# A change to a kernel

A Trainium2 kernel in raw Bass. Each change is traced through the code before it is run; then its result is given, and at the end why.

## The kernel

This version passes the check below.

~~~python
from contextlib import ExitStack
import concourse.bass as bass
from concourse import mybir
F32 = mybir.dt.float32
I32 = mybir.dt.int32
U32 = mybir.dt.uint32
ALU = mybir.AluOpType
ACT = mybir.ActivationFunctionType
P = 128
Q = 32
QUADS = P // Q
SLOTS = 32
GROUP = 4
BANKS = 2
PASSES = ((0, 16), (16, 28))
def chunks(g0, g1):
    return (g1 - g0) // QUADS
def pair_place(f, g):
    chunk0 = 0
    for g0, g1 in PASSES:
        if g < g1:
            return SLOTS * ((g - g0) // chunks(g0, g1)) + f, chunk0 + (g - g0) % chunks(g0, g1)
        chunk0 += chunks(g0, g1)
def dlrm_tower(nc, dense, ids, tables, w1_dense, w1_pairs, w2, vectors, out):
    B, D = dense.shape
    F = len(tables) + 1
    TILES = B // P
    N1, N2 = w1_dense.shape[2], w2.shape[2]
    C1, C2 = N1 // P, N2 // P
    FIRST, SECOND = PASSES
    CF, CS = chunks(*FIRST), chunks(*SECOND)
    WIDE = QUADS * (FIRST[1] - FIRST[0])
    GROUPS = [range(k, min(k + GROUP, F)) for k in range(0, F, GROUP)]
    NG = len(GROUPS)
    UNITS = 4
    UQ = Q // UNITS
    FIRST_GROUPS = FIRST[1] // GROUP
    LAST = TILES - 1
    assert C1 == 4 and C2 == 2 and D == P and NG == 7
    with ExitStack() as ctx:
        def sb(name, shape, dt=F32):
            return ctx.enter_context(nc.sbuf_tensor(name, shape, dt))
        def ps(name, shape):
            return ctx.enter_context(nc.psum_tensor(name, shape, F32))
        def sem(name):
            return ctx.enter_context(nc.semaphore(name))
        ids_sb = sb("ids_sb", [P, TILES, F - 1], I32)
        dense_sb = sb("dense_sb", [P, TILES, D])
        rows = sb("rows", [P, TILES, F - 1, D])
        cols = sb("cols", [P, TILES, P, SLOTS])
        pairs = sb("pairs", [P, TILES, CF + CS, P])
        identity = sb("identity", [P, P])
        w1d = sb("w1d", [P, 2, N1])
        w1ds = sb("w1ds", [P, N1])
        w1p = sb("w1p", [P, CF + CS, N1])
        w2s = sb("w2s", [P, C1, N2])
        vec = sb("vec", [P, C1 + C2 + C2])
        h1 = sb("h1", [P, C1, P])
        h2 = sb("h2", [P, C2, P])
        y = sb("y", [1, B])
        b1, b2, w3 = vec[:, 0:C1], vec[:, C1:C1 + C2], vec[:, C1 + C2:C1 + 2 * C2]
        y_tiles = y[:, :].rearrange("o (q k t) -> o t k q", k=QUADS, t=TILES)
        turned = ps("turned", [P, BANKS, GROUP, P])
        gram = ps("gram", [P, Q * WIDE])
        layer_ps = ps("layer_ps", [P, 2, 4 * P])
        h1_ps = [layer_ps[:, n // 2, n % 2 * P:(n % 2 + 1) * P] for n in range(C1)]
        h2_ps = [layer_ps[:, m, 2 * P:3 * P] for m in range(C2)]
        y_ps = layer_ps[0:1, 0, 3 * P:4 * P]
        ids_landed = sem("ids_landed")
        dense_landed = sem("dense_landed")
        gathered = [[sem(f"gathered{t}_{k}") for k in range(NG)] for t in range(TILES)]
        w1d_landed = sem("w1d_landed")
        w1p_landed = sem("w1p_landed")
        w2_landed = sem("w2_landed")
        vec_landed = sem("vec_landed")
        identity_zeroed = sem("identity_zeroed")
        identity_ready = sem("identity_ready")
        cols_zeroed = sem("cols_zeroed")
        w1d_summed = sem("w1d_summed")
        group_turned = [sem(f"group_turned{b}") for b in range(BANKS)]
        group_copied = [sem(f"group_copied{b}") for b in range(BANKS)]
        unit_done = sem("unit_done")
        unit_moved = [sem(f"unit_moved_{e}") for e in ("act", "dve")]
        first_done = sem("first_done")
        first_moved = [sem(f"first_moved_{e}") for e in ("act", "dve")]
        second_done = [sem(f"second_done_half{h}") for h in range(2)]
        second_moved = [sem(f"second_moved_{e}") for e in ("act", "dve")]
        h1_done = [sem(f"h1_done_{e}") for e in ("act", "dve")]
        h1_relued = [sem(f"h1_relued_{e}") for e in ("act", "dve")]
        h2_done = [sem(f"h2_done_{e}") for e in ("act", "dve")]
        h2_relued = [sem(f"h2_relued_{e}") for e in ("act", "dve")]
        y_done = sem("y_done")
        y_copied = sem("y_copied")
        y_stored = sem("y_stored")
        def bank(t, k):
            return (t * NG + k) % BANKS
        def uses(t, k, b):
            return (t * NG + k + BANKS - 1 - b) // BANKS
        block = ctx.enter_context(nc.Block())
        @block.sync
        def _(sp):
            sp.dma_start(ids_sb[:], ids.rearrange("(p t) f -> p t f", t=TILES)).then_inc(ids_landed, 16)
            sp.dma_start(dense_sb[:], dense.rearrange("(p t) d -> p t d", t=TILES)).then_inc(dense_landed, 16)
            sp.wait_ge(y_copied, TILES)
            sp.dma_start(out.rearrange("b o -> o b"), y[:]).then_inc(y_stored, 16)
            sp.wait_ge(y_stored, 16)
        @block.gpsimd
        def _(pool):
            pool.memset(identity[:], 0.0).then_inc(identity_zeroed, 1)
            pool.wait_ge(identity_zeroed, 1)
            pool.affine_select(out=identity[:], in_=identity[:], compare_op=ALU.not_equal, fill=1.0, base=0,
                               pattern=[[-1, P]], channel_multiplier=1).then_inc(identity_ready, 1)
            pool.wait_ge(ids_landed, 16)
            for t in range(TILES):
                for k in range(NG):
                    for f in GROUPS[k]:
                        if f > 0:
                            pool.indirect_dma_start(
                                rows[:, t, f - 1, :], None, tables[f - 1], bass.IndirectOffsetOnAxis(
                                    ap=ids_sb[:, t, f - 1:f].bitcast(U32), axis=0)
                            ).then_inc(gathered[t][k], 16)
        @block.tensor
        def _(pe):
            def transposes(t, k):
                b = bank(t, k)
                if t == 0 and k == 0:
                    pe.wait_ge(dense_landed, 16)
                pe.wait_ge(gathered[t][k], 16 * (len(GROUPS[k]) - (k == 0)))
                if uses(t, k, b) > 0:
                    pe.wait_ge(group_copied[b], uses(t, k, b))
                for n, f in enumerate(GROUPS[k]):
                    row = dense_sb[:, t, :] if f == 0 else rows[:, t, f - 1, :]
                    last = pe.transpose(turned[:, b, n, :], row, identity[:])
                last.then_inc(group_turned[b], 1)
            def wait_for_cols(t, groups):
                for b in range(BANKS):
                    pe.wait_ge(group_copied[b], uses(t, groups, b))
            def gram_of(t, q, slot, g0, g1):
                four = cols[:, t, QUADS * q:QUADS * (q + 1), :]
                return pe.matmul(gram[:, slot:slot + QUADS * (g1 - g0)], four.rearrange("d k f -> d (k f)"),
                                 four[:, :, g0:g1], start=True, stop=True)
            def gram_units(t, u0, u1):
                for u in range(u0, u1):
                    if UNITS * t + u >= 2:
                        for moved in unit_moved:
                            pe.wait_ge(moved, UNITS * t + u - 1)
                    for q in range(u * UQ, (u + 1) * UQ):
                        last = gram_of(t, q, q % (2 * UQ) * P, 0, SECOND[1])
                    last.then_inc(unit_done, 1)
            def gram_first(t):
                wait_for_cols(t, FIRST_GROUPS)
                for moved in unit_moved:
                    pe.wait_ge(moved, UNITS * t)
                for q in range(Q):
                    last = gram_of(t, q, q * WIDE, *FIRST)
                last.then_inc(first_done, 1)
            def gram_second(t):
                wait_for_cols(t, NG)
                for moved in first_moved:
                    pe.wait_ge(moved, 1)
                for half in range(2):
                    for q in range(half * Q // 2, (half + 1) * Q // 2):
                        last = gram_of(t, q, q * WIDE, SECOND[1] - FIRST[1], SECOND[1])
                    last.then_inc(second_done[half], 1)
            def layer1(n, weights, rhs, start=False, stop=False):
                return pe.matmul(h1_ps[n], weights[:, n * P:(n + 1) * P], rhs,
                                 start=start and n % 2 == 0, stop=stop, skip_group_check=True)
            def layer1_dense(t):
                pe.wait_ge(w1d_summed, 1)
                if t > 0:
                    pe.wait_ge(y_copied, t)
                for n in range(C1):
                    layer1(n, w1ds, cols[:, t, :, 0].rearrange("d (q k) -> d k q", k=QUADS), start=True)
            def layer1_pairs(t, c0, c1):
                pe.wait_ge(w1p_landed, 16)
                for c in range(c0, c1):
                    for n in range(C1):
                        last = layer1(n, w1p[:, c, :], pairs[:, t, c, :], stop=(c == CF + CS - 1))
                        if c == CF + CS - 1 and n % 2 == 1:
                            last.then_inc(h1_done[n // 2], 1)
            def layer2(t):
                pe.wait_ge(w2_landed, 16)
                for m in range(C2):
                    for n in range(C1):
                        if m == 0 and n % 2 == 0:
                            pe.wait_ge(h1_relued[n // 2], t + 1)
                        last = pe.matmul(h2_ps[m], w2s[:, n, m * P:(m + 1) * P], h1[:, n, :],
                                         start=(n == 0), stop=(n == C1 - 1))
                    last.then_inc(h2_done[m], 1)
            def layer3(t):
                pe.wait_ge(vec_landed, 16)
                for m in range(C2):
                    pe.wait_ge(h2_relued[m], t + 1)
                    last = pe.matmul(y_ps, w3[:, m:m + 1], h2[:, m, :], start=(m == 0), stop=(m == C2 - 1))
                last.then_inc(y_done, 1)
            pe.wait_ge(identity_ready, 1)
            for t in range(TILES):
                for k in range(NG):
                    s = t - 1
                    if s >= 0 and k == 0:
                        wait_for_cols(s, NG)
                        gram_units(s, 0, 2)
                    if s >= 0 and k == 1:
                        gram_units(s, 2, 4)
                        layer1_dense(s)
                    if s >= 0 and k == 2:
                        for moved in unit_moved:
                            pe.wait_ge(moved, UNITS * (s + 1))
                        layer1_pairs(s, 0, CF)
                    if s >= 0 and k == 3:
                        layer1_pairs(s, CF, CF + CS)
                    if s >= 0 and k == 4:
                        layer2(s)
                    if t == LAST and k == 4:
                        gram_first(t)
                    if s >= 0 and k == 5:
                        layer3(s)
                    transposes(t, k)
            gram_second(LAST)
            layer1_dense(LAST)
            layer1_pairs(LAST, 0, CF)
            for moved in second_moved:
                pe.wait_ge(moved, 1)
            layer1_pairs(LAST, CF, CF + CS)
            layer2(LAST)
            layer3(LAST)
        def copy_group(eng, copy, t, k):
            b = bank(t, k)
            eng.wait_ge(group_turned[b], uses(t, k, b) + 1)
            f0, n = GROUPS[k][0], len(GROUPS[k])
            copy(cols[:, t, :, f0:f0 + n].rearrange("d b f -> d f b"),
                 turned[:, b, 0:n, :]).then_inc(group_copied[b], 1)
        def move(copy, t, e, q0, q1, products, g0, g1, c0):
            n = chunks(g0, g1)
            for quad in (2 * e, 2 * e + 1):
                for j in range(QUADS):
                    last = copy(pairs[Q * j:Q * (j + 1), t, c0:c0 + n, Q * quad + q0:Q * quad + q1],
                                products[Q * quad:Q * (quad + 1), :, quad, n * j:n * (j + 1)]
                                .rearrange("f q c -> f c q"))
            return last
        def move_units(eng, copy, t, e, u0, u1):
            for u in range(u0, u1):
                eng.wait_ge(unit_done, UNITS * t + u + 1)
                unit = gram[:, u % 2 * UQ * P:(u % 2 + 1) * UQ * P].rearrange("f (q n) -> f q n", n=P)
                unit = unit[:, :, 0:QUADS * SECOND[1]].rearrange("f q (k g) -> f q k g", k=QUADS)
                q0, q1 = u * UQ, (u + 1) * UQ
                move(copy, t, e, q0, q1, unit[:, :, :, 0:FIRST[1]], *FIRST, 0)
                move(copy, t, e, q0, q1, unit[:, :, :, FIRST[1]:SECOND[1]], *SECOND, CF).then_inc(unit_moved[e], 1)
        def move_first(eng, copy, t, e):
            eng.wait_ge(first_done, 1)
            products = gram[:, :].rearrange("f (q k g) -> f q k g", k=QUADS, g=FIRST[1])
            move(copy, t, e, 0, Q, products, *FIRST, 0).then_inc(first_moved[e], 1)
        def move_second(eng, copy, t, e):
            products = gram[:, :].rearrange("f (q k g) -> f q k g", k=QUADS, g=FIRST[1])
            products = products[:, :, :, FIRST[1] - (SECOND[1] - SECOND[0]):]
            for half in range(2):
                eng.wait_ge(second_done[half], 1)
                q0, q1 = half * Q // 2, (half + 1) * Q // 2
                last = move(copy, t, e, q0, q1, products[:, q0:q1], *SECOND, CF)
            last.then_inc(second_moved[e], 1)
        @block.scalar
        def _(act):
            def relu_h1(t):
                act.wait_ge(h1_done[0], t + 1)
                for n in range(2):
                    last = act.activation(h1[:, n, :], h1_ps[n], ACT.Relu, bias=b1[:, n:n + 1])
                last.then_inc(h1_relued[0], 1)
            def relu_h2(t):
                act.wait_ge(h2_done[0], t + 1)
                act.activation(h2[:, 0, :], h2_ps[0], ACT.Relu, bias=b2[:, 0:1]).then_inc(h2_relued[0], 1)
            act.wait_ge(ids_landed, 16)
            act.dma_start(w1d[:], w1_dense).then_inc(w1d_landed, 16)
            act.dma_start(w1p[:], w1_pairs).then_inc(w1p_landed, 16)
            act.dma_start(vec[:], vectors).then_inc(vec_landed, 16)
            act.dma_start(w2s[:], w2).then_inc(w2_landed, 16)
            act.wait_ge(vec_landed, 16)
            act.wait_ge(cols_zeroed, 1)
            for t in range(TILES):
                for k in range(NG):
                    s = t - 1
                    if s >= 0 and k == 0:
                        move_units(act, act.copy, s, 0, 0, 2)
                    if s >= 0 and k == 1:
                        move_units(act, act.copy, s, 0, 2, 4)
                    if s >= 0 and k == 4:
                        relu_h1(s)
                        relu_h2(s)
                    if t == LAST and k == 4:
                        move_first(act, act.copy, t, 0)
                    if bank(t, k) == 0:
                        copy_group(act, act.copy, t, k)
            move_second(act, act.copy, LAST, 0)
            relu_h1(LAST)
            relu_h2(LAST)
        @block.vector
        def _(dve):
            def relu_h1(t):
                dve.wait_ge(h1_done[1], t + 1)
                for n in range(2, C1):
                    last = dve.tensor_scalar(h1[:, n, :], h1_ps[n], b1[:, n:n + 1], 0.0, ALU.add, ALU.max)
                last.then_inc(h1_relued[1], 1)
            def relu_h2(t):
                dve.wait_ge(h2_done[1], t + 1)
                dve.tensor_scalar(h2[:, 1, :], h2_ps[1], b2[:, 1:2], 0.0, ALU.add, ALU.max).then_inc(h2_relued[1], 1)
            def copy_y(t):
                dve.wait_ge(y_done, t + 1)
                dve.tensor_copy(y_tiles[:, t, :, :],
                                y_ps.rearrange("o (k q) -> o k q", k=QUADS)).then_inc(y_copied, 1)
            for t in range(LAST):
                dve.memset(cols[:, t, :, F:SLOTS], 0.0)
            dve.memset(cols[:, LAST, :, FIRST[1]:SLOTS], 0.0).then_inc(cols_zeroed, 1)
            dve.wait_ge(w1d_landed, 16)
            dve.tensor_tensor(w1ds[:], w1d[:, 0, :], w1d[:, 1, :], ALU.add).then_inc(w1d_summed, 1)
            dve.wait_ge(vec_landed, 16)
            dve.wait_ge(cols_zeroed, 1)
            for t in range(TILES):
                for k in range(NG):
                    s = t - 1
                    if s >= 0 and k == 0:
                        move_units(dve, dve.tensor_copy, s, 1, 0, 2)
                    if s >= 0 and k == 1:
                        move_units(dve, dve.tensor_copy, s, 1, 2, 4)
                    if s >= 0 and k == 4:
                        relu_h1(s)
                        relu_h2(s)
                    if t == LAST and k == 4:
                        move_first(dve, dve.tensor_copy, t, 1)
                    if s >= 0 and k == 5:
                        copy_y(s)
                    if bank(t, k) == 1:
                        copy_group(dve, dve.tensor_copy, t, k)
            move_second(dve, dve.tensor_copy, LAST, 1)
            relu_h1(LAST)
            relu_h2(LAST)
            copy_y(LAST)
def kernel(**inputs):
    import numpy as np
    import concourse.bacc as bacc
    from concourse.bass_utils import run_bass_kernel_spmd
    a = {k: np.ascontiguousarray(v) for k, v in inputs.items()}
    dense, ids = a["r_dense_features"], a["ids"]
    tables = [a[f"tbl_{n}"] for n in range(ids.shape[1])]
    w1, w2, w3 = a["W_top1"], a["W_top2"], a["W_top3"]
    D, F, N1 = dense.shape[1], len(tables) + 1, w1.shape[1]
    w1_dense = np.ascontiguousarray(np.stack([w1[:D], w1[-D:]], axis=1))
    w1_pairs = np.zeros((P, sum(chunks(*p) for p in PASSES), N1), w1.dtype)
    row = D
    for f in range(F):
        for g in range(f + 1, F):
            w1_pairs[pair_place(f, g)] = w1[row]
            row += 1
    arrays = {
        "dense": dense, "ids": ids,
        **{f"table{n}": t for n, t in enumerate(tables)},
        "w1_dense": w1_dense, "w1_pairs": w1_pairs,
        "w2": np.ascontiguousarray(w2.reshape(N1 // P, P, -1).transpose(1, 0, 2)),
        "vectors": np.concatenate([v.reshape(-1, P).T for v in (a["b_top1"], a["b_top2"], w3)], axis=1),
    }
    nc = bacc.Bacc("TRN2", target_bir_lowering=False, num_devices=1)
    ap = {k: nc.dram_tensor(k, v.shape, mybir.dt.from_np(v.dtype), kind="ExternalInput").ap()
          for k, v in arrays.items()}
    out = nc.dram_tensor("out", (dense.shape[0], 1), F32, kind="ExternalOutput").ap()
    dlrm_tower(nc, ap["dense"], ap["ids"], [ap[f"table{n}"] for n in range(len(tables))],
               ap["w1_dense"], ap["w1_pairs"], ap["w2"], ap["vectors"], out)
    arrays = {k: np.ascontiguousarray(v) for k, v in arrays.items()}
    return run_bass_kernel_spmd(nc, [arrays], core_ids=[0]).results[0]["out"]
~~~

## The check

Each version is built for the chip and then run in the instruction-level simulator with its race detector on. The run must end, and the outputs must be finite and agree with the reference within bounds. A version can fail by a data race, a semaphore race, a deadlock, NaN or inf, wrong values, a read of memory that it has not written, or a refusal by the build. The simulator fills memory that was never written with NaN and refuses most reads of bytes that still belong to an earlier tile.

## Change 1, to the kernel above

~~~diff
--- before.py
+++ after.py
@@ -2,6 +2,8 @@
 import concourse.bass as bass
 from concourse import mybir
 F32 = mybir.dt.float32
+BF16 = mybir.dt.bfloat16
+F16 = mybir.dt.float16
 I32 = mybir.dt.int32
 U32 = mybir.dt.uint32
 ALU = mybir.AluOpType
@@ -11,6 +13,8 @@
 QUADS = P // Q
 SLOTS = 32
 GROUP = 4
+RESIDENT = 4
+PARTS = 3
 BANKS = 2
 PASSES = ((0, 16), (16, 28))
 def chunks(g0, g1):
@@ -21,22 +25,25 @@
         if g < g1:
             return SLOTS * ((g - g0) // chunks(g0, g1)) + f, chunk0 + (g - g0) % chunks(g0, g1)
         chunk0 += chunks(g0, g1)
-def dlrm_tower(nc, dense, ids, tables, w1_dense, w1_pairs, w2, vectors, out):
+def dlrm_tower(nc, dense, ids, small, tables, w1_dense, w1_pairs, w2, vectors, out):
     B, D = dense.shape
-    F = len(tables) + 1
+    F = len(small) + 1 + len(tables)
     TILES = B // P
     N1, N2 = w1_dense.shape[2], w2.shape[2]
     C1, C2 = N1 // P, N2 // P
     FIRST, SECOND = PASSES
     CF, CS = chunks(*FIRST), chunks(*SECOND)
     WIDE = QUADS * (FIRST[1] - FIRST[0])
-    GROUPS = [range(k, min(k + GROUP, F)) for k in range(0, F, GROUP)]
+    GROUPS = [range(g, min(g + GROUP, F)) for g in range(RESIDENT, F, GROUP)]
     NG = len(GROUPS)
     UNITS = 4
     UQ = Q // UNITS
-    FIRST_GROUPS = FIRST[1] // GROUP
+    FIRST_GROUPS = -(-(FIRST[1] - RESIDENT) // GROUP)
     LAST = TILES - 1
-    assert C1 == 4 and C2 == 2 and D == P and NG == 7
+    V = small[0].shape[0]
+    VP = next(p for p in range(P, 0, -1) if V % p == 0)
+    VC = V // VP
+    assert C1 == 4 and C2 == 2 and D == P and NG >= 6 and TILES * P == 512 and V <= 2048
     with ExitStack() as ctx:
         def sb(name, shape, dt=F32):
             return ctx.enter_context(nc.sbuf_tensor(name, shape, dt))
@@ -46,10 +53,19 @@
             return ctx.enter_context(nc.semaphore(name))
         ids_sb = sb("ids_sb", [P, TILES, F - 1], I32)
         dense_sb = sb("dense_sb", [P, TILES, D])
-        rows = sb("rows", [P, TILES, F - 1, D])
+        rows = sb("rows", [P, TILES, len(tables), D])
         cols = sb("cols", [P, TILES, P, SLOTS])
-        pairs = sb("pairs", [P, TILES, CF + CS, P])
+        pairs = sb("pairs", [P, 2, CF + CS, P])
         identity = sb("identity", [P, P])
+        table = sb("table", [VP, RESIDENT, VC, D])
+        residue = sb("residue", [VP, VC, D])
+        parts = sb("parts", [VP, 2, PARTS, VC, D], BF16)
+        onehot = sb("onehot", [VP, 2, VC, TILES * P], BF16)
+        small_ids = sb("small_ids", [P, TILES, RESIDENT], F16)
+        all_ids = sb("all_ids", [VP, 2, TILES * P], F16)
+        identity16 = sb("identity16", [P, P], F16)
+        row_index = sb("row_index", [VP, VC], I32)
+        row_number = sb("row_number", [VP, VC])
         w1d = sb("w1d", [P, 2, N1])
         w1ds = sb("w1ds", [P, N1])
         w1p = sb("w1p", [P, CF + CS, N1])
@@ -63,11 +79,26 @@
         turned = ps("turned", [P, BANKS, GROUP, P])
         gram = ps("gram", [P, Q * WIDE])
         layer_ps = ps("layer_ps", [P, 2, 4 * P])
+        ids_ps = [gram[0:VP, j * TILES * P:(j + 1) * TILES * P] for j in range(2)]
+        found_ps = [gram[:, (2 + j) * TILES * P:(3 + j) * TILES * P] for j in range(2)]
         h1_ps = [layer_ps[:, n // 2, n % 2 * P:(n % 2 + 1) * P] for n in range(C1)]
         h2_ps = [layer_ps[:, m, 2 * P:3 * P] for m in range(C2)]
         y_ps = layer_ps[0:1, 0, 3 * P:4 * P]
         ids_landed = sem("ids_landed")
         dense_landed = sem("dense_landed")
+        table_landed = [sem(f"table_landed{j}") for j in range(RESIDENT)]
+        row_index_ready = sem("row_index_ready")
+        lookup_ready = sem("lookup_ready")
+        row_number_ready = sem("row_number_ready")
+        ids_spread = sem("ids_spread")
+        ids_copied = sem("ids_copied")
+        onehot_ready = sem("onehot_ready")
+        high_ready = sem("high_ready")
+        residue_ready = sem("residue_ready")
+        middle_ready = sem("middle_ready")
+        low_ready = sem("low_ready")
+        found = sem("found")
+        found_copied = sem("found_copied")
         gathered = [[sem(f"gathered{t}_{k}") for k in range(NG)] for t in range(TILES)]
         w1d_landed = sem("w1d_landed")
         w1p_landed = sem("w1p_landed")
@@ -101,6 +132,12 @@
         def _(sp):
             sp.dma_start(ids_sb[:], ids.rearrange("(p t) f -> p t f", t=TILES)).then_inc(ids_landed, 16)
             sp.dma_start(dense_sb[:], dense.rearrange("(p t) d -> p t d", t=TILES)).then_inc(dense_landed, 16)
+            for j in range(RESIDENT):
+                sp.dma_start(table[:, j], small[j].rearrange("(p c) d -> p c d", c=VC)).then_inc(table_landed[j], 16)
+            sp.dma_start(w1d[:], w1_dense).then_inc(w1d_landed, 16)
+            sp.dma_start(vec[:], vectors).then_inc(vec_landed, 16)
+            sp.dma_start(w1p[:], w1_pairs).then_inc(w1p_landed, 16)
+            sp.dma_start(w2s[:], w2).then_inc(w2_landed, 16)
             sp.wait_ge(y_copied, TILES)
             sp.dma_start(out.rearrange("b o -> o b"), y[:]).then_inc(y_stored, 16)
             sp.wait_ge(y_stored, 16)
@@ -110,13 +147,15 @@
             pool.wait_ge(identity_zeroed, 1)
             pool.affine_select(out=identity[:], in_=identity[:], compare_op=ALU.not_equal, fill=1.0, base=0,
                                pattern=[[-1, P]], channel_multiplier=1).then_inc(identity_ready, 1)
+            pool.iota(row_index[:], pattern=[[1, VC]], base=0, channel_multiplier=VC).then_inc(row_index_ready, 1)
             pool.wait_ge(ids_landed, 16)
             for t in range(TILES):
                 for k in range(NG):
                     for f in GROUPS[k]:
-                        if f > 0:
+                        n = f - RESIDENT - 1
+                        if n >= 0:
                             pool.indirect_dma_start(
-                                rows[:, t, f - 1, :], None, tables[f - 1], bass.IndirectOffsetOnAxis(
+                                rows[:, t, n, :], None, tables[n], bass.IndirectOffsetOnAxis(
                                     ap=ids_sb[:, t, f - 1:f].bitcast(U32), axis=0)
                             ).then_inc(gathered[t][k], 16)
         @block.tensor
@@ -129,9 +168,29 @@
                 if uses(t, k, b) > 0:
                     pe.wait_ge(group_copied[b], uses(t, k, b))
                 for n, f in enumerate(GROUPS[k]):
-                    row = dense_sb[:, t, :] if f == 0 else rows[:, t, f - 1, :]
+                    row = dense_sb[:, t, :] if f == RESIDENT else rows[:, t, f - RESIDENT - 1, :]
                     last = pe.transpose(turned[:, b, n, :], row, identity[:])
                 last.then_inc(group_turned[b], 1)
+            def spread_ids(j):
+                if j == 0:
+                    pe.wait_ge(lookup_ready, 1)
+                if j >= 2:
+                    pe.wait_ge(ids_copied, j - 1)
+                for t in range(TILES):
+                    last = pe.matmul(ids_ps[j % 2][:, t * P:(t + 1) * P],
+                                     small_ids[:, t, j:j + 1].to_broadcast([P, VP]), identity16[:],
+                                     start=True, stop=True)
+                last.then_inc(ids_spread, 1)
+            def look_up(j):
+                pe.wait_ge(onehot_ready, j + 1)
+                if j >= 2:
+                    pe.wait_ge(found_copied, j - 1)
+                for part, ready in enumerate((high_ready, middle_ready, low_ready)):
+                    pe.wait_ge(ready, j + 1)
+                    for c in range(VC):
+                        last = pe.matmul(found_ps[j % 2], parts[:, j % 2, part, c, :], onehot[:, j % 2, c, :],
+                                         start=(part == 0 and c == 0), stop=(part == PARTS - 1 and c == VC - 1))
+                last.then_inc(found, 1)
             def wait_for_cols(t, groups):
                 for b in range(BANKS):
                     pe.wait_ge(group_copied[b], uses(t, groups, b))
@@ -170,12 +229,12 @@
                 if t > 0:
                     pe.wait_ge(y_copied, t)
                 for n in range(C1):
-                    layer1(n, w1ds, cols[:, t, :, 0].rearrange("d (q k) -> d k q", k=QUADS), start=True)
+                    layer1(n, w1ds, cols[:, t, :, RESIDENT].rearrange("d (q k) -> d k q", k=QUADS), start=True)
             def layer1_pairs(t, c0, c1):
                 pe.wait_ge(w1p_landed, 16)
                 for c in range(c0, c1):
                     for n in range(C1):
-                        last = layer1(n, w1p[:, c, :], pairs[:, t, c, :], stop=(c == CF + CS - 1))
+                        last = layer1(n, w1p[:, c, :], pairs[:, t % 2, c, :], stop=(c == CF + CS - 1))
                         if c == CF + CS - 1 and n % 2 == 1:
                             last.then_inc(h1_done[n // 2], 1)
             def layer2(t):
@@ -193,11 +252,19 @@
                     pe.wait_ge(h2_relued[m], t + 1)
                     last = pe.matmul(y_ps, w3[:, m:m + 1], h2[:, m, :], start=(m == 0), stop=(m == C2 - 1))
                 last.then_inc(y_done, 1)
+            spread_ids(0)
+            spread_ids(1)
+            pe.wait_ge(cols_zeroed, 1)
             pe.wait_ge(identity_ready, 1)
             for t in range(TILES):
                 for k in range(NG):
+                    if t == 0 and k < RESIDENT:
+                        look_up(k)
+                        if k + 2 < RESIDENT:
+                            spread_ids(k + 2)
                     s = t - 1
                     if s >= 0 and k == 0:
+                        pe.wait_ge(found_copied, RESIDENT)
                         wait_for_cols(s, NG)
                         gram_units(s, 0, 2)
                     if s >= 0 and k == 1:
@@ -234,7 +301,7 @@
             n = chunks(g0, g1)
             for quad in (2 * e, 2 * e + 1):
                 for j in range(QUADS):
-                    last = copy(pairs[Q * j:Q * (j + 1), t, c0:c0 + n, Q * quad + q0:Q * quad + q1],
+                    last = copy(pairs[Q * j:Q * (j + 1), t % 2, c0:c0 + n, Q * quad + q0:Q * quad + q1],
                                 products[Q * quad:Q * (quad + 1), :, quad, n * j:n * (j + 1)]
                                 .rearrange("f q c -> f c q"))
             return last
@@ -261,6 +328,7 @@
         @block.scalar
         def _(act):
             def relu_h1(t):
+                act.wait_ge(vec_landed, 16)
                 act.wait_ge(h1_done[0], t + 1)
                 for n in range(2):
                     last = act.activation(h1[:, n, :], h1_ps[n], ACT.Relu, bias=b1[:, n:n + 1])
@@ -268,15 +336,32 @@
             def relu_h2(t):
                 act.wait_ge(h2_done[0], t + 1)
                 act.activation(h2[:, 0, :], h2_ps[0], ACT.Relu, bias=b2[:, 0:1]).then_inc(h2_relued[0], 1)
-            act.wait_ge(ids_landed, 16)
-            act.dma_start(w1d[:], w1_dense).then_inc(w1d_landed, 16)
-            act.dma_start(w1p[:], w1_pairs).then_inc(w1p_landed, 16)
-            act.dma_start(vec[:], vectors).then_inc(vec_landed, 16)
-            act.dma_start(w2s[:], w2).then_inc(w2_landed, 16)
-            act.wait_ge(vec_landed, 16)
-            act.wait_ge(cols_zeroed, 1)
+            def copy_ids(j):
+                act.wait_ge(ids_spread, j + 1)
+                if j >= 2:
+                    act.wait_ge(onehot_ready, j - 1)
+                act.copy(all_ids[:, j % 2, :], ids_ps[j % 2]).then_inc(ids_copied, 1)
+            def split_table(j):
+                act.wait_ge(table_landed[j], 16)
+                if j >= 2:
+                    act.wait_ge(found, j - 1)
+                act.copy(parts[:, j % 2, 0], table[:, j]).then_inc(high_ready, 1)
+                act.wait_ge(residue_ready, j + 1)
+                act.copy(parts[:, j % 2, 1], residue[:]).then_inc(middle_ready, 1)
+            def copy_found(j):
+                act.wait_ge(found, j + 1)
+                act.copy(cols[:, :, :, j].rearrange("d t b -> d (t b)"), found_ps[j % 2]).then_inc(found_copied, 1)
+            copy_ids(0)
+            split_table(0)
+            copy_ids(1)
             for t in range(TILES):
                 for k in range(NG):
+                    if t == 0 and k < RESIDENT:
+                        if k + 1 < RESIDENT:
+                            split_table(k + 1)
+                        if k + 2 < RESIDENT:
+                            copy_ids(k + 2)
+                        copy_found(k)
                     s = t - 1
                     if s >= 0 and k == 0:
                         move_units(act, act.copy, s, 0, 0, 2)
@@ -295,6 +380,7 @@
         @block.vector
         def _(dve):
             def relu_h1(t):
+                dve.wait_ge(vec_landed, 16)
                 dve.wait_ge(h1_done[1], t + 1)
                 for n in range(2, C1):
                     last = dve.tensor_scalar(h1[:, n, :], h1_ps[n], b1[:, n:n + 1], 0.0, ALU.add, ALU.max)
@@ -306,15 +392,42 @@
                 dve.wait_ge(y_done, t + 1)
                 dve.tensor_copy(y_tiles[:, t, :, :],
                                 y_ps.rearrange("o (k q) -> o k q", k=QUADS)).then_inc(y_copied, 1)
+            def one_hot(j):
+                dve.wait_ge(ids_copied, j + 1)
+                if j >= 2:
+                    dve.wait_ge(found, j - 1)
+                for c in range(VC):
+                    last = dve.tensor_scalar(onehot[:, j % 2, c, :], all_ids[:, j % 2, :], row_number[:, c:c + 1],
+                                             None, ALU.is_equal)
+                last.then_inc(onehot_ready, 1)
+            def split_table(j):
+                if j > 0:
+                    dve.wait_ge(low_ready, j)
+                dve.wait_ge(high_ready, j + 1)
+                dve.tensor_tensor(residue[:], table[:, j], parts[:, j % 2, 0], ALU.subtract).then_inc(residue_ready, 1)
+                dve.wait_ge(middle_ready, j + 1)
+                dve.tensor_tensor(parts[:, j % 2, 2], residue[:], parts[:, j % 2, 1],
+                                  ALU.subtract).then_inc(low_ready, 1)
+            dve.wait_ge(identity_ready, 1)
+            dve.tensor_copy(identity16[:], identity[:])
+            dve.wait_ge(ids_landed, 16)
+            dve.tensor_copy(small_ids[:], ids_sb[:, :, 0:RESIDENT]).then_inc(lookup_ready, 1)
+            dve.wait_ge(row_index_ready, 1)
+            dve.tensor_copy(row_number[:], row_index[:]).then_inc(row_number_ready, 1)
+            dve.wait_ge(row_number_ready, 1)
+            one_hot(0)
+            split_table(0)
             for t in range(LAST):
                 dve.memset(cols[:, t, :, F:SLOTS], 0.0)
-            dve.memset(cols[:, LAST, :, FIRST[1]:SLOTS], 0.0).then_inc(cols_zeroed, 1)
-            dve.wait_ge(w1d_landed, 16)
-            dve.tensor_tensor(w1ds[:], w1d[:, 0, :], w1d[:, 1, :], ALU.add).then_inc(w1d_summed, 1)
-            dve.wait_ge(vec_landed, 16)
-            dve.wait_ge(cols_zeroed, 1)
+            dve.memset(cols[:, LAST, :, RESIDENT + FIRST_GROUPS * GROUP:SLOTS], 0.0).then_inc(cols_zeroed, 1)
             for t in range(TILES):
                 for k in range(NG):
+                    if t == 0 and k + 1 < RESIDENT:
+                        one_hot(k + 1)
+                        split_table(k + 1)
+                    if t == 0 and k == RESIDENT:
+                        dve.wait_ge(w1d_landed, 16)
+                        dve.tensor_tensor(w1ds[:], w1d[:, 0, :], w1d[:, 1, :], ALU.add).then_inc(w1d_summed, 1)
                     s = t - 1
                     if s >= 0 and k == 0:
                         move_units(dve, dve.tensor_copy, s, 1, 0, 2)
@@ -342,16 +455,21 @@
     tables = [a[f"tbl_{n}"] for n in range(ids.shape[1])]
     w1, w2, w3 = a["W_top1"], a["W_top2"], a["W_top3"]
     D, F, N1 = dense.shape[1], len(tables) + 1, w1.shape[1]
+    small_rows = min(len(t) for t in tables)
+    small = [n for n, t in enumerate(tables) if len(t) == small_rows][:RESIDENT]
+    order = small + [n for n in range(len(tables)) if n not in small]
+    slot = {n: s + (s >= len(small)) for s, n in enumerate(order)}
+    slot_of = [len(small)] + [slot[n] for n in range(len(tables))]
     w1_dense = np.ascontiguousarray(np.stack([w1[:D], w1[-D:]], axis=1))
     w1_pairs = np.zeros((P, sum(chunks(*p) for p in PASSES), N1), w1.dtype)
     row = D
     for f in range(F):
         for g in range(f + 1, F):
-            w1_pairs[pair_place(f, g)] = w1[row]
+            w1_pairs[pair_place(*sorted((slot_of[f], slot_of[g])))] = w1[row]
             row += 1
     arrays = {
-        "dense": dense, "ids": ids,
-        **{f"table{n}": t for n, t in enumerate(tables)},
+        "dense": dense, "ids": ids[:, order],
+        **{f"table{s}": tables[n] for s, n in enumerate(order)},
         "w1_dense": w1_dense, "w1_pairs": w1_pairs,
         "w2": np.ascontiguousarray(w2.reshape(N1 // P, P, -1).transpose(1, 0, 2)),
         "vectors": np.concatenate([v.reshape(-1, P).T for v in (a["b_top1"], a["b_top2"], w3)], axis=1),
@@ -360,7 +478,8 @@
     ap = {k: nc.dram_tensor(k, v.shape, mybir.dt.from_np(v.dtype), kind="ExternalInput").ap()
           for k, v in arrays.items()}
     out = nc.dram_tensor("out", (dense.shape[0], 1), F32, kind="ExternalOutput").ap()
-    dlrm_tower(nc, ap["dense"], ap["ids"], [ap[f"table{n}"] for n in range(len(tables))],
+    dlrm_tower(nc, ap["dense"], ap["ids"], [ap[f"table{s}"] for s in range(len(small))],
+               [ap[f"table{s}"] for s in range(len(small), len(order))],
                ap["w1_dense"], ap["w1_pairs"], ap["w2"], ap["vectors"], out)
     arrays = {k: np.ascontiguousarray(v) for k, v in arrays.items()}
     return run_bass_kernel_spmd(nc, [arrays], core_ids=[0]).results[0]["out"]
~~~

### Trace

1. Hunks in order.
- Constants `BF16`, `F16`, `RESIDENT=4`, `PARTS=3`.
- Shapes: `F` = small + 1 + tables; `GROUPS` start at 4; `FIRST_GROUPS`; `VP`, `VC`; TILES = 4.
- SBUF: `rows` shrinks, `pairs` gets 2 slots, lookup buffers added.
- PSUM: `ids_ps`, `found_ps` alias `gram`; 13 new semaphores.
- SP: four table loads and the weight loads.
- Pool: `iota`, gathers re-indexed.
- PE: dense slot 4, `spread_ids`, `look_up`, `pairs[t % 2]`, new waits.
- ACT: DMAs and the `ids_landed`, `vec_landed`, `cols_zeroed` waits removed; `copy_ids`, `split_table`, `copy_found` added.
- DVE: `one_hot`, `split_table`, three conversions, last memset start, `w1ds` moved, two waits removed.
- Host: table order, `slot_of`.

2. Counts. The old `NG == 7` puts F in 25..28; take F = 27. `range(4, 27, 4)` gives 6 groups, so NG = 6 (also for F = 25..28). `bank(t,k)` = k % 2. FIRST_GROUPS = 3, covering slots 4..15; slots 0..3 come from the lookup. The last memset starts at 4 + 12 = 16, as before. Group 0 holds slots 4..7, slot 4 is dense (n = -1), three gathers, and the wait is 16·(4−1) = 48. Slot 5 reads `ids_sb` column 4 and `tables[0]` = order[4]. These agree. The steps at k = 4 and k = 5 still exist.

3. Host mapping. `slot` gives s for s < 4 and s + 1 above; dense gets 4. `pair_place` gets the sorted pair, and the Gram products are symmetric, so each weight row meets its product. The table sizes are not printed: four tables must share the smallest size V.

4. Space. Per partition: `cols` 64 KiB, `rows` 4·22·512 = 44 KiB, `pairs` 7 KiB, weights and small tensors about 31 KiB, near 146 KiB. The lookup adds VC·(2048 + 512 + 1536 + 2048) = 6 KiB per VC, plus 2.3 KiB. For V = 1000, VP = 125 and VC = 8: 48 KiB, total about 196 KiB, under the roughly 208 KiB usable. V is not printed, so the exact total cannot be formed. PSUM gets no new tensor.

5. PSUM aliases. `gram` is 2048 fp32, four banks: `ids_ps[0]`, `ids_ps[1]`, `found_ps[0]`, `found_ps[1]` take one each. In `spread_ids` four matmuls with `start=True` write separate columns of one bank. The Trainium skill, "PSUM — Partial Sum Buffer", says a first matmul clears bits, not data, so earlier columns survive. `look_up` is one group with one start. Reuse of `ids_ps[0]` at j = 2 waits `ids_copied >= 1`; `found_ps[0]` at j = 2 waits `found_copied >= 1`. Can `gram_units(0, 0, 2)` overwrite a bank ACT still reads? It follows `pe.wait_ge(found_copied, RESIDENT)`; `ids_copied` = 4 lies behind `one_hot(3)`, `look_up(3)` and `copy_found(3)`. Closed.

6. Values. Ids below 2048 are exact in fp16 and the assert bounds V. `row_index` = p·VC + c matches "(p c) d". The one-hot is 0 or 1 in bf16; three bf16 parts carry about 24 bits and sum in fp32. Column t·128 + p of `found_ps` matches "d (t b)". Matmul operands pair fp16 with fp16 and bf16 with bf16. The stationary operand `to_broadcast([P, VP])` has step 0 in its free dim; the Trainium skill does not say whether the build accepts that.

7. `identity16`. DVE writes it with no increment; `lookup_ready` rides on the next copy, into `small_ids`. PE waits `lookup_ready >= 1` and reads both. The order rests on the later DVE instruction's increment covering the earlier one; the DVE queue is strict FIFO per the PSUM page, and `relu_h1`, `move` signal in this same last-instruction form. This is the thinnest edge so far. `row_number` has its own wait `row_number_ready`.

8. `residue` and `parts`. DVE `split_table(j)` writes `residue` after `low_ready >= j`, which is its own last read, and that read followed `middle_ready >= j`, ACT's read. `table[:, j]` is read after `high_ready >= j+1`, behind `table_landed[j]`. ACT rewrites `parts[:, 0, 0]` at j = 2 after `found >= 1`; `look_up(0)` waited `low_ready >= 1`, so DVE's reads are also done. DVE's write of part 2 follows `middle_ready >= 3`, which inherits `found >= 1`. `all_ids` reuse waits `onehot_ready >= j−1`; `onehot` reuse waits `found >= j−1`. Each semaphore has one incrementing engine.

9. Progress at t = 0. Queues:
- PE: s0, s1, [cols_zeroed], L0, s2, T0, L1, s3, T1, L2, T2, L3, T3, T4, T5.
- ACT: ci0, sp0, ci1, sp1, ci2, cf0, cg0, sp2, ci3, cf1, sp3, cf2, cg2, cf3, cg4.
- DVE: oh0, sp0, memsets, oh1, sp1, oh2, sp2, cg1, oh3, sp3, cg3, w1ds, cg5.
ACT sp1 needs DVE sp1, behind oh1, which needs ci1: done. ci2 needs s2, behind L0, which needs only j = 0 work. DVE oh2 needs ci2 and found 1. DVE sp2 needs ACT sp2, behind cg0, which needs T0: no wait on DVE. ci3 needs s3 behind L1, whose inputs are ready, and `onehot_ready >= 2`. ACT sp3 needs found 2, then `residue_ready >= 4` from DVE sp3, behind cg1 (T1, reachable) and oh3 (ci3, found 2). L2 needs cf1's predecessor cf0 only. T2 needs cg0. L3 needs `found_copied >= 2` and sp3. T3 needs cg1. No cycle appears.

10. Removed `cols_zeroed` waits. For t = 3 the memset covers slots 16..31, of which 16..26 are later overwritten by `copy_group` on both engines. Every `copy_group` waits `group_turned`, raised by a transpose issued after `pe.wait_ge(cols_zeroed, 1)`, so the order passes through PE. `copy_found` writes slots 0..3, outside every memset, also behind that wait. `gram_first(3)` reads all 32 slots as weights while groups 3..5 are pending: it waits `uses(3,3,0)` = 11 and `uses(3,3,1)` = 10, which is groups 0..2. Could cg(3,3) on DVE write slots 16..19 during those reads? T(3,3) is issued before `gram_first` at k = 4, and DVE runs cg(3,3) at k = 3 with no order to it.

11. That suspicion needs the old numbers. Before, NG = 7, FIRST_GROUPS = 4: groups 0..3 were all the transposes issued before k = 4, and group 4 (slots 16..19) was transposed after `gram_first`. Now group 3 holds slots 16..19 and is transposed at k = 3, before `if t == LAST and k == 4: gram_first(t)`, a line the diff leaves unchanged. Bank of (3,3) is 21 % 2 = 1. Bank-1 uses before it number 10 (indices 1, 3, …, 19), so cg(3,3) is the 11th increment of `group_copied[1]`. `gram_first` waits for 10 there, and T(3,3) itself waited 10. `unit_moved >= 12` was raised at k = 1, earlier than the copy. `layer2(2)` at k = 4 precedes `gram_first` and waits `h1_relued[1] >= 3`; DVE's `relu_h1(2)` at t = 3, k = 4 comes after cg(3,3) in DVE's FIFO queue. So PE's wait covers the copy by the same queue-order edge as step 7, and the suspicion closes, though only on that edge. Later groups 4 and 5 are transposed after `gram_first`, and their copies wait `group_turned`, raised behind those matmuls, which complete in program order.

12. `pairs[t % 2]`. Moves for tile 2 overwrite slot 0 after `unit_done`, raised by matmuls behind `layer1_pairs(0)`. `move_first(3)` writes slot 1, last read by tile 1; tile 2 reads slot 0. No overlap in time. `vec_landed` now sits in both `relu_h1`, ahead of `relu_h2`. `w1ds` precedes its first use at t = 1, k = 1.

13. Weighing. No certain fault was found. The riskiest access is cg(3,3)'s write of `cols[:, 3, :, 16:20]` against `gram_first`'s reads, closed by `pe.wait_ge(h1_relued[n // 2], t + 1)` in `layer2(2)`; a race there would be the first failure if that edge did not count. A refusal over space or the broadcast operand is possible next. The forecast is a pass.

Verdict before the run: it passes the check (chance of passing: 66 in 100).

### Result

The version passed the check.

## Why change 1 passed

A near version failed with a data race:

~~~text
RaceCondition: Single-core race (core 0)
WRITE(residue) without proper synchronization with prior op READ(residue) which is DVE instruction #13, but this WRITE is only synchronized with DVE instructions through #12.
Prior Instruction I-1364 : DVE TensorTensor wait:S[middle_ready]>=1 out=[dt.bfloat16@parts_set+2048:[[6144, 125], [1, 1024]]] in=[dt.float32@residue_set:[[1024, 125], [1, 1024]], dt.bfloat16@parts_set+1024:[[6144, 125], [1, 1024]]] op=AluOpType.subtract  update:S[low_ready]++1
[cut]
~~~

From that version to this one:

~~~diff
--- before.py
+++ after.py
@@ -402,4 +402,6 @@
                 last.then_inc(onehot_ready, 1)
             def split_table(j):
+                if j > 0:
+                    dve.wait_ge(low_ready, j)
                 dve.wait_ge(high_ready, j + 1)
                 dve.tensor_tensor(residue[:], table[:, j], parts[:, j % 2, 0], ALU.subtract).then_inc(residue_ready, 1)
~~~

The most fragile place is `residue`. It has one slot, reused for all four small tables, while `parts`, `onehot` and `all_ids` have two. In DVE `split_table(j)` the first subtract writes `residue[:]`; the previous trip's second subtract read it and incremented `low_ready`.

The near version lacked `if j > 0: dve.wait_ge(low_ready, j)`. The message names I-1364, the subtract that waits `middle_ready >= 1`, reads `residue` and increments `low_ready`: trip 0's second subtract. The write is likely trip 1's first subtract. Its only wait, `high_ready >= 2`, comes from ACT's copy of `table[:, 1]`, which ACT issues behind `residue_ready >= 1`. That reaches DVE instruction #12, likely trip 0's first subtract, and not #13.

The deciding rule comes from the message: a DVE write over bytes an earlier DVE instruction read needs a wait whose semaphore path reaches that read, or an explicit drain; queue position is not counted. The added wait supplies it, and through `middle_ready` also covers ACT's read. `residue` is new in this change.

The Trainium skill, "VectorE: DVE Perf Modes", measures stale data for same-engine read-after-write and says nothing of write-after-read, so the message is stricter than the page. Here at least 12 DVE instructions (4 memsets, 8 one-hot compares, since the message's 1024 elements at D = 128 make VC = 8) lie between the pair. Chip behaviour: not run.

The trace in hindsight. Step 8 decided it: it names `low_ready >= j` as the wait behind DVE's last read of `residue`. Step 11 closed the `gram_first` suspicion, so step 10's "with no order to it" was false; indices 21, 11 and 10 recount correctly.

Step 9 is false in "L2 needs cf1's predecessor cf0 only": `look_up(2)` also waits `onehot_ready`, `high_ready`, `middle_ready` and `low_ready` >= 3. No cycle follows. Step 1's "13 new semaphores" is also false: `table_landed` holds four, so 13 names make 16 semaphores.

Steps 2 to 4 rested on unprinted sizes (F = 27, V = 1000); the message's 125 partitions by 1024 elements confirm VP = 125, VC = 8. The pass settles, for build and simulator, that the buffers fit, the `to_broadcast([P, VP])` operand, and that a wait on a later DVE increment covers earlier DVE instructions (steps 7, 11).

To carry over. When a change adds a single-slot scratch buffer that VectorE reads in one trip and rewrites in the next, check that the rewrite comes behind a wait on a semaphore whose chain reaches that read's increment or a later VectorE one, or behind an explicit drain. A wait routed through another engine may cover only an earlier instruction.
